# A change to a kernel

A Trainium2 kernel in raw Bass. Each change is traced through the code before it is run; then its result is given, and at the end why.

## The inputs

From the reference program:

~~~python
kernel_name = 'mk_macaron_d2_jaxref_r8_13ceb9'
~~~

The reference program's inputs, by name, type and shape:

~~~text
L0_attn_x: float32 [8, 256, 128]
L0_attn_w_qkv: float32 [384, 128]
L0_attn_b_qkv: float32 [384]
L0_attn_w_lepe: float32 [128, 1, 3]
L0_attn_b_lepe: float32 [128]
L0_ffn_router_w: float32 [64, 128]
L0_ffn_w_gate: float32 [64, 128, 96]
L0_ffn_w_up: float32 [64, 128, 96]
L0_ffn_w_down: float32 [64, 96, 128]
L0_ffn_ws_gate_up: float32 [128, 192]
L0_ffn_ws_down: float32 [96, 128]
L1_attn_Wq: float32 [128, 1024]
L1_attn_bq: float32 [1024]
L1_attn_Wk: float32 [128, 1024]
L1_attn_Wv: float32 [128, 1024]
L1_attn_Wproj: float32 [1024, 128]
L1_attn_bproj: float32 [128]
L1_attn_Wr: float32 [128, 160]
L1_attn_br: float32 [160]
L1_attn_b_nd: float32 [10, 128]
L1_ffn_Wg: float32 [128, 8]
L1_ffn_bg: float32 [8]
L1_ffn_W1: float32 [8, 128, 512]
L1_ffn_b1: float32 [8, 512]
L1_ffn_W2: float32 [8, 512, 128]
L1_ffn_b2: float32 [8, 128]
~~~

## The kernel

This version passes the check below. Parts that the changes do not touch are left out, as marked.

~~~python
from contextlib import ExitStack
import numpy as np
import concourse.bass as bass
from concourse import mybir
F32 = mybir.dt.float32
BF16 = mybir.dt.bfloat16
I32 = mybir.dt.int32
F32R = mybir.dt.float32r
ALU = mybir.AluOpType
ACT = mybir.ActivationFunctionType
AX = mybir.AxisListType
ds = bass.ds
P = 128
BATCH = 8
SEQ = 256
TOKENS = BATCH * SEQ
TILES = TOKENS // P
BLOCK = 512
EPS = 1e-5
E0, TOP0, F0, CAPACITY = 64, 8, 96, 64
E1, F1 = 8, 512
FC1 = F1 // P
class Chain:
    def __init__(self, sem, start=0):
        self.sem, self.n = sem, start
    def on(self, ins):
        self.n += 1
        ins.then_inc(self.sem, 1)
        return self.n
class Core:
    def __init__(self, nc, ctx):
        self.nc, self.ctx = nc, ctx
        self.stage_sems = []
        self.indirect_sems = [ctx.enter_context(nc.semaphore(f"indirect{i}")) for i in range(8)]
        self.indirect_counts = [0] * 8
    def sem(self, name):
        s = self.ctx.enter_context(self.nc.semaphore(name))
        self.stage_sems.append(s)
        return s
    def indirect(self, totals):
        own = [(self.indirect_sems[i], self.indirect_counts[i]) for i in range(len(totals))]
        for i, n in enumerate(totals):
            self.indirect_counts[i] += n
        return own
def wait_sent(eng, sent, n):
    sem, before = sent
    eng.wait_ge(sem, before + n)
def bcast(ap, n):
    return ap.unsqueeze(len(ap.shape)).to_broadcast(list(ap.shape) + [n])
def constants(core):
    nc, ctx = core.nc, core.ctx
    core.x = ctx.enter_context(nc.sbuf_tensor("x", [P, TILES, P], F32))
    core.ident = ctx.enter_context(nc.sbuf_tensor("ident", [P, P], F32))
    core.identb = ctx.enter_context(nc.sbuf_tensor("identb", [P, P], BF16))
    core.tri = ctx.enter_context(nc.sbuf_tensor("tri", [P, P], BF16))
    core.ones = ctx.enter_context(nc.sbuf_tensor("ones", [P, P], BF16))
    core.psum = ctx.enter_context(nc.psum_tensor("psum", [P, 8, 512], F32))
    core.bank = [core.psum[:, i, :] for i in range(8)]
    core.const_filled = core.sem("const_filled")
    core.const_ready = core.sem("const_ready")
    def pool(eng):
        eng.memset(core.ident[:, :], 0.0).then_inc(core.const_filled, 1)
        eng.memset(core.identb[:, :], 0.0).then_inc(core.const_filled, 1)
        eng.memset(core.tri[:, :], 1.0).then_inc(core.const_filled, 1)
        eng.memset(core.ones[:, :], 1.0).then_inc(core.const_ready, 1)
        eng.wait_ge(core.const_filled, 3)
        for m in (core.ident, core.identb):
            eng.affine_select(out=m[:, :], in_=m[:, :], compare_op=ALU.not_equal, fill=1.0,
                              base=0, pattern=[[-1, P]], channel_multiplier=1).then_inc(core.const_ready, 1)
        eng.affine_select(out=core.tri[:, :], in_=core.tri[:, :], compare_op=ALU.is_ge, fill=0.0,
                          base=0, pattern=[[1, P]], channel_multiplier=-1).then_inc(core.const_ready, 1)
    return pool
class LayerNorm:
    def __init__(self, core, ctx, name, xn=None):
        nc = core.nc
        self.core = core
        sb = lambda n, s, d=F32: ctx.enter_context(nc.sbuf_tensor(f"{name}_{n}", s, d))
        self.xn = sb("xn", [P, TILES, P]) if xn is None else xn
        self.xnT = sb("xnT", [P, TOKENS])
# ... lines 80 to 92 left out
    def vector(self, dve):
        c = Chain(self.chain)
        def step(ins):
            dve.wait_ge(c.sem, c.on(ins))
# ... lines 97 to 107 left out
        step(dve.tensor_tensor(t, rstd, rstd, ALU.mult))
        step(dve.tensor_tensor(t, t, ve, ALU.mult))
        step(dve.tensor_scalar(t, t, -0.5, 1.5, ALU.mult, ALU.add))
        step(dve.tensor_tensor(rstd, rstd, t, ALU.mult))
        for t in range(TILES):
            dve.tensor_scalar(self.xn[:, t, :], x[:, t, :], self.mean_var[:, t, 0:1], self.rstd[:, t:t + 1],
                              ALU.subtract, ALU.mult).then_inc(self.xn_ready, 1)
    def tensor(self, pe):
        for t in range(TILES):
            pe.wait_ge(self.xn_ready, t + 1)
            last = pe.transpose(self.ps[t // 4][:, P * (t % 4):P * (t % 4) + P], self.xn[:, t, :],
                                self.core.ident[:, :])
            if t % 4 == 3:
                last.then_inc(self.turned, 1)
    def scalar(self, act):
        act.wait_ge(self.var_ready, 1)
        act.activation(self.std[:, :], self.ve[:, :], ACT.Sqrt).then_inc(self.std_ready, 1)
        for q in range(4):
            act.wait_ge(self.turned, q + 1)
            act.activation(self.xnT[:, 512 * q:512 * q + 512], self.ps[q][:, :], ACT.Copy).then_inc(self.xnT_ready, 1)
# ... lines 128 to 133 left out
    pe.matmul(out, lhs[1], rhs[0], start=start, stop=False)
    pe.matmul(out, lhs[0], rhs[1], start=False, stop=False)
    return pe.matmul(out, lhs[0], rhs[0], start=False, stop=stop)
def mixture_one(core, name, ctx, w):
    nc = core.nc
# ... lines 139 to 151 stand in the diff
    rows = sb("rows", [P, K, TILES, ROW])
    ln = LayerNorm(core, ctx, name, xn=rows[:, 0, :, 0:P])
    empty = sb("empty", [P, ROW])
    wg = sb("wg", [P, E1])
    bg = sb("bg", [P, E1])
    logit = sb("logit", [P, TILES, 2 * E1])
    top = sb("top", [P, TILES, 8])
    repl = sb("repl", [P, TILES, 2 * E1])
    taken = sb("taken", [P, TILES, E1])
    sel = sb("sel", [P, TILES, E1], BF16)
    chosen = sb("chosen", [P, E1], BF16)
    chosen_f = sb("chosen_f", [P, E1])
    lower = sb("lower", [P, E1, E1])
    fill = sb("fill", [P, E1])
    cmp = sb("cmp", [P, E1, E1])
    tiles_of = sb("tiles_of", [P, E1])
# ... lines 168 to 177 stand in the diff
    lowp = sb("lowp", [P, TILES])
    slot = sb("slot", [P, K, TILES], I32)
    most = sb("most", [P, TILES])
    ex = sb("ex", [P, TILES, E1])
    total = sb("total", [P, TILES])
# ... lines 183 to 196 stand in the diff
    ps_logit = bank[7].rearrange("p (a n) -> p a n", a=4)
    ps_rank = bank[4][:, 0:P]
    ps_count = bank[5][:, 0:E1]
    sem = lambda n: core.sem(f"{name}_{n}")
    loaded = sem("loaded")
    empty_filled = sem("empty_filled")
    numbered = sem("numbered")
    lower_filled = sem("lower_filled")
    lower_ready = sem("lower_ready")
# ... lines 206 to 211 left out
    chosen_ready = sem("chosen_ready")
    ranked = sem("ranked")
    counted = sem("counted")
    experts_ready = sem("experts_ready")
# ... lines 216 to 223 stand in the diff
    h_done = sem("h_done")
    relu_done = sem("relu_done")
    y_done = sem("y_done")
    y_ready = sem("y_ready")
    back_loaded = [sem(f"back_loaded{i}") for i in range(4)]
    def sync(sp):
        sp.dma_start(wg[:, :], w["Wg"]).then_inc(loaded, 16)
        sp.dma_start(bg[:, :], w["bg"].unsqueeze(0).to_broadcast([P, E1])).then_inc(loaded, 16)
        sp.wait_ge(empty_filled, 2)
# ... lines 233 to 259 stand in the diff
    def gpsimd(pool):
        pool.memset(empty[:, 0:P], 0.0).then_inc(empty_filled, 1)
        pool.iota(empty[:, P:ROW].bitcast(I32), [[0, ROW - P]], base=NOWHERE, channel_multiplier=0).then_inc(empty_filled, 1)
        pool.iota(rows[:, :, :, P:P + 1].rearrange("p k t n -> p k (t n)").bitcast(I32), [[1, K], [K, TILES]], base=0,
                  channel_multiplier=K * TILES).then_inc(numbered, 1)
        pool.memset(rows[:, :, :, P + 1:ROW], 0.0).then_inc(numbered, 1)
        pool.memset(logit[:, :, E1:2 * E1], ABSENT).then_inc(absent_filled, 1)
        pool.memset(lower[:, :, :], 1.0).then_inc(lower_filled, 1)
        pool.iota(fill[:, :], [[SLOTS, E1]], base=0, channel_multiplier=0,
# ... lines 269 to 274 stand in the diff
        pool.wait_ge(emptied, 16)
        pool.wait_ge(numbered, 2)
        pool.wait_ge(rows_doubled, 1)
        pool.wait_ge(slots_ready, 2)
        for k in range(K):
            for t in range(TILES):
                pool.indirect_dma_start(slots_dram[:, :], bass.IndirectOffsetOnAxis(ap=slot[:, k, t:t + 1], axis=0),
                                        rows[:, k, t, :], None, bounds_check=PASSES * SLOTS - 1,
# ... lines 283 to 293 stand in the diff
        for q in range(4):
            pe.wait_ge(ln.xnT_ready, q + 1)
            for i in range(4 * q, 4 * q + 4):
                last = pe.matmul(ps_logit[:, i // 4, E1 * (i % 4):E1 * (i % 4) + E1], ln.xnT[:, P * i:P * i + P],
                                 wg[:, :], start=True, stop=True)
# ... lines 299 to 304 stand in the diff
                             stop=(d == TILES - 1), skip_group_check=True)
# ... lines 306 to 334 stand in the diff
            if i + 1 < PASSES:
                turn(i + 1)
            hidden(i)
            if i >= 1:
                down(i - 1)
        down(PASSES - 1)
    def scalar(act):
        ln.scalar(act)
        act.wait_ge(ln.xn_ready, TILES)
# ... lines 344 to 357 stand in the diff
        def step(ins):
            dve.wait_ge(c_.sem, c_.on(ins))
        def over_tiles(ap):
            return ap.unsqueeze(1).to_broadcast([P, TILES, E1])
        dve.wait_ge(logits_done, 1)
        dve.wait_ge(absent_filled, 1)
        step(dve.tensor_tensor(logit[:, :, 0:E1].rearrange("p (a b) e -> p a b e", b=4),
                               ps_logit[:, :, 0:4 * E1].rearrange("p a (b e) -> p a b e", b=4),
                               bg[:, :].unsqueeze(1).unsqueeze(1).to_broadcast([P, 4, 4, E1]), ALU.add))
# ... lines 367 to 370 left out
        step(dve.memset(top[:, :, K:8], ABSENT))
        for t in range(TILES):
            last = dve.match_replace(repl[:, t, :], top[:, t, :], logit[:, t, :], TAKEN)
        step(last)
        dve.tensor_scalar(sel[:, :, :], repl[:, :, 0:E1], 1.0e38, None, ALU.is_gt).then_inc(sel_ready, 1)
        step(dve.tensor_scalar(taken[:, :, :], repl[:, :, 0:E1], 1.0e38, None, ALU.is_gt))
        step(dve.tensor_reduce(chosen_f[:, :], taken[:, :, :].rearrange("p t e -> p e t"), AX.X, ALU.add))
# ... lines 378 to 384 stand in the diff
        step(dve.tensor_tensor(cmp[:, :, :], lower[:, :, :], tiles_of[:, :].unsqueeze(1).to_broadcast([P, E1, E1]),
                               ALU.mult))
        step(dve.tensor_reduce(first_tile[:, :], cmp[:, :, :], AX.X, ALU.add))
        step(dve.tensor_scalar(offset[:, :], first_tile[:, :], float(SLOTS), None, ALU.mult))
        dve.wait_ge(ranked, 1)
        step(dve.tensor_tensor(place[:, :, :], ps_rank.rearrange("p (t e) -> p t e", e=E1), over_tiles(offset[:, :]),
                               ALU.add))
        step(dve.tensor_tensor(place[:, :, :], place[:, :, :], taken[:, :, :], ALU.mult))
        dve.tensor_reduce(both[:, :], place[:, :, :], AX.X, ALU.add)
        step(dve.tensor_reduce(high[:, :], place[:, :, :], AX.X, ALU.max))
        dve.tensor_scalar(slot[:, 1, :], high[:, :], -1.0, None, ALU.add).then_inc(slots_ready, 1)
        step(dve.tensor_tensor(lowp[:, :], both[:, :], high[:, :], ALU.subtract))
# ... lines 397 to 405 stand in the diff
        step(dve.tensor_reduce(den[:, :], ex[:, :, :], AX.X, ALU.add))
# ... lines 407 to 436 stand in the diff
                for t in range(4 * q, 4 * q + 4):
                    last = dve.scalar_tensor_tensor(core.x[:, t, :], back[:, t, k, :], weight[:, k, t:t + 1],
                                                    core.x[:, t, :], ALU.mult, ALU.add)
                step(last)
    return dict(sync=sync, gpsimd=gpsimd, tensor=tensor, scalar=scalar, vector=vector)
def mixture_zero(core, name, ctx, w):
    nc = core.nc
    sb = lambda n, s, d=F32: ctx.enter_context(nc.sbuf_tensor(f"{name}_{n}", s, d))
    ln = LayerNorm(core, ctx, name)
    bank = core.bank
# ... lines 447 to 449 left out
    WSLOTS = 10
    QUADS = E0 // WE
    CE = BLOCK // CAPACITY
# ... lines 453 to 461 left out
    ex = sb("ex", [P, TILES, E0])
# ... lines 463 to 465 left out
    base = sb("base", [P, TILES, E0])
# ... lines 467 to 471 left out
    count = sb("count", [1, 1], I32)
    zeros = sb("zeros", [P, BLOCK], BF16)
# ... lines 474 to 477 left out
    S = sb("S", [P, RING, BLOCK], BF16)
# ... lines 479 to 481 left out
    act_s = sb("act_s", [F0, 2, BLOCK])
    hT = sb("hT", [F0, 2, BLOCK])
# ... lines 484 to 489 left out
    ST = sb("ST", [P, RING, BLOCK])
    summed = sb("summed", [P, P])
    sem = lambda n: core.sem(f"{name}_{n}")
# ... lines 493 to 501 left out
    weights_ready = sem("weights_ready")
    rounded = sem("rounded")
    cut = sem("cut")
# ... lines 505 to 514 left out
    w_loaded = [sem(f"w_loaded{i}") for i in range(WSLOTS)]
# ... lines 516 to 520 left out
    y_done = sem("y_done")
# ... lines 522 to 540 left out
    def sync(sp):
# ... lines 542 to 544 left out
        sp.dma_start(number[:, :], w["slot_number"].unsqueeze(0).to_broadcast([P, CAPACITY])).then_inc(loaded, 16)
        for q in range(QUADS):
            s = q % WSLOTS
            if q >= WSLOTS:
                sp.wait_ge(y_done, q - WSLOTS + 1)
            sp.dma_start(wgu[s][:, :, :], w["gate_up"][:, WE * q:WE * q + WE, :]).then_inc(w_loaded[s], 16)
            sp.dma_start(wd[s][:, :, :], w["down"][:, WE * q:WE * q + WE, :]).then_inc(w_loaded[s], 16)
    def gpsimd(pool):
        pool.memset(zeros[:, :], 0.0).then_inc(filled, 1)
        pool.memset(place[:, TILES, :], 0.0).then_inc(filled, 1)
        for i, (value, rest, parts) in enumerate(three_parts):
            for k, (full, out) in enumerate(((value, rest), (rest, parts[2]))):
                pool.wait_ge(rounded, 2 * i + (k + 1))
                pool.tensor_tensor(out, full, parts[k], ALU.subtract).then_inc(cut, 1)
# ... lines 559 to 562 left out
    def tensor(pe):
# ... lines 564 to 571 left out
        def shared(q):
            gate, up = bank[2 * (q % 2)], bank[2 * (q % 2) + 1]
            xq = ln.xnT[:, BLOCK * q:BLOCK * q + BLOCK]
            if q >= 2:
                pe.wait_ge(sh_added, q - 1)
            pe.matmul(gate[0:F0, :], wsgu[:, 0:F0], xq, start=True, stop=True)
            pe.matmul(up[0:F0, :], wsgu[:, F0:2 * F0], xq, start=True, stop=True).then_inc(sh_gu, 1)
        def shared_out(q):
            pe.wait_ge(sh_h, q + 1)
            for t in range(4):
                last = pe.matmul(bank[2 * (q % 2)][:, P * t:P * t + P], hT[:, q % 2, P * t:P * t + P], wsd[:, :],
# ... lines 583 to 590 left out
        for h in range(2):
            m = mask[:, 8 * h:8 * h + 8, :].rearrange("p t e -> p (t e)")
            pe.matmul(bank[4 + h], core.tri[:, :], m, start=True, stop=True)
            last = pe.matmul(bank[6 + h], core.ones[:, :], m, start=True, stop=True)
# ... lines 595 to 602 left out
        n = pe.value_load(count[0:1, 0:1], min_val=1, max_val=TILES)
# ... lines 604 to 606 left out
        for half in range(2):
# ... lines 608 to 612 left out
            with pe.Fori(0, n) as t:
                for k in range(HALF):
                    pe.wait_ge(s_made[half], t * HALF + (k + 1))
                    for i in range(3):
                        pe.matmul(bank[k], xpart[:, i, ds(t, 1), :].rearrange("p t n -> p (t n)"), S[:, k, :],
                                  start=False, stop=False, skip_group_check=True)
                    for j in range(WP):
                        p = (half * HALF + k) * WP + j
                        rhs = wpart[:, ds(t, 1), 2 * p:2 * p + 2, :].rearrange("p t e i -> p (t e i)")
# ... lines 622 to 628 left out
        def gate_up(q):
            s = q % WSLOTS
            pe.wait_ge(w_loaded[s], 32 * (q // WSLOTS + 1))
# ... lines 632 to 639 left out
        def turn_hidden(q):
# ... lines 641 to 643 left out
            for j in range(2):
                last = pe.transpose(turned_bank(q)[:, P * j:P * j + P], hidden[:, q % 2, j, :], core.ident[:, :])
            last.then_inc(h_turned, 1)
        def down(q):
# ... lines 648 to 657 left out
            last.then_inc(y_done, 1)
# ... lines 659 to 696 left out
    def scalar(act):
        def copy(out, in_):
            return act.activation(out, in_, ACT.Copy)
# ... lines 700 to 703 left out
        act.activation(ex[:, :, :], ex[:, :, :], ACT.Exp).then_inc(exp_done, 1)
# ... lines 705 to 709 left out
        for q in range(4):
# ... lines 711 to 714 left out
            if q == 1:
                round_part(0, 1)
                act.wait_ge(weights_ready, 1)
# ... lines 718 to 721 left out
        n = act.value_load(count[0:1, 0:1], min_val=1, max_val=TILES)
        for k in range(2 * HALF):
            act.wait_ge(gathered, k + 1)
            act.activation(XT[:, BLOCK * k:BLOCK * k + BLOCK], bank[k % HALF], ACT.Copy).then_inc(xt_ready, 1)
# ... lines 726 to 738 left out
        with act.Fori(0, n) as t:
            for k in range(CHUNKS):
                act.wait_ge(c_turned, t * CHUNKS + (k + RING + 1))
                act.wait_ge(combined, t * CHUNKS + (k + 1))
                copy(ST[:, k % RING, :].bitcast(F32R), bank[k % RING].bitcast(BF16)[:, 0:BLOCK]).then_inc(st_ready, 1)
    def vector(dve):
        ln.vector(dve)
        c = Chain(chain)
        def step(ins):
            dve.wait_ge(c.sem, c.on(ins))
        def shared_hidden(q):
# ... lines 750 to 752 left out
            dve.tensor_tensor(hT[:, q % 2, :], act_s[:, q % 2, :], bank[2 * (q % 2) + 1][0:F0, :],
                              ALU.mult).then_inc(sh_h, 1)
        def shared_add(q):
            dve.wait_ge(sh_y, q + 1)
            xq = core.x[:, 4 * q:4 * q + 4, :]
            dve.scalar_tensor_tensor(xq, bank[2 * (q % 2)].rearrange("p (t n) -> p t n", n=P), 0.5, xq,
                                     ALU.mult, ALU.add).then_inc(sh_added, 1)
        most, den = (col[:, i, :] for i in range(2))
        dve.wait_ge(logits_done, 1)
        for h in range(2):
            lg = bank[4 + h].rearrange("p (t e) -> p t e", e=E0)
            step(dve.tensor_reduce(most[:, 8 * h:8 * h + 8], lg, AX.X, ALU.max))
            step(dve.tensor_tensor(ex[:, 8 * h:8 * h + 8, :], lg, bcast(most[:, 8 * h:8 * h + 8], E0), ALU.subtract))
        dve.sem_inc(shifted, 1)
        dve.wait_ge(exp_done, 1)
        for i in range(TILES):
            last = dve.max(top[:, i, :], ex[:, i, :])
        step(last)
        shared_hidden(0)
        for i in range(TILES):
            last = dve.match_replace(repl[:, i, :], top[:, i, :], ex[:, i, :], -1.0)
# ... lines 774 to 778 left out
        step(dve.scalar_tensor_tensor(weight[:, :, :], repl[:, :, :], 0.0, ex[:, :, :], ALU.is_lt, ALU.mult))
        step(dve.tensor_reduce(den, top[:, :, :], AX.X, ALU.add))
        step(dve.reciprocal(den, den))
        step(dve.tensor_scalar(den, den, 0.5, None, ALU.mult))
        step(dve.tensor_tensor(weight[:, :, :], weight[:, :, :], bcast(den, E0), ALU.mult))
        dve.sem_inc(weights_ready, 1)
# ... lines 785 to 787 left out
        step(dve.memset(base[:, 0, :], 0.0))
        for i in range(TILES - 1):
            tot = bank[6 + i // 8][:, E0 * (i % 8):E0 * (i % 8) + E0]
            step(dve.tensor_tensor(base[:, i + 1, :], base[:, i, :], tot, ALU.add))
        step(dve.tensor_reduce(room[:, 0, :], base[0:1, :, :], AX.X, ALU.min))
        step(dve.tensor_scalar(room[:, 1, :], room[:, 0, :], float(CAPACITY), None, ALU.is_lt))
        step(dve.tensor_reduce(count_f[:, :], room[:, 1, :], AX.X, ALU.add))
# ... lines 795 to 797 left out
        for h in range(2):
            cum = bank[4 + h].rearrange("p (t e) -> p t e", e=E0)
            bh = base[:, 8 * h:8 * h + 8, :]
            step(dve.tensor_tensor(bh, bh, cum, ALU.add))
        step(dve.scalar_tensor_tensor(base[:, :, :], base[:, :, :], float(CAPACITY), base[:, :, :], ALU.is_le, ALU.mult))
        step(dve.tensor_tensor(place[:, 0:TILES, :], base[:, :, :], mask[:, :, :], ALU.mult))
# ... lines 804 to 806 left out
        n = dve.value_load(count[0:1, 0:1], min_val=1, max_val=TILES)
        def make_chunk(t, k, slot):
            return dve.tensor_tensor(S[:, slot, :].rearrange("p (t e n) -> p t e n", t=1, n=CAPACITY),
                                     bcast(place[:, ds(t, 1), CE * k:CE * k + CE], CAPACITY),
                                     number[:, :].unsqueeze(1).unsqueeze(1).to_broadcast([P, 1, CE, CAPACITY]),
                                     ALU.is_equal)
# ... lines 813 to 820 left out
        step(dve.tensor_reduce(wboth[:, :, :], bank[4][:, 0:6 * PAIRS].rearrange("p (q e i) -> p q e i", e=2, i=3),
                               AX.X, ALU.add))
# ... lines 823 to 827 left out
        def take_hidden(q):
# ... lines 829 to 831 left out
            dve.tensor_tensor(hidden[:, q % 2, :, :], gate[:, q % 2, :, :], gate_up_bank(q)[:, :, F0:2 * F0],
                              ALU.mult).then_inc(h_ready, 1)
        def take_turned(q):
            dve.wait_ge(h_turned, q + 1)
            if q >= 2:
                dve.wait_ge(y_done, q - 1)
            dve.tensor_copy(hiddenT[:, q % 2, :], turned_bank(q)).then_inc(hT_ready, 1)
        def take_outputs(g):
            dve.wait_ge(y_done, 2 * g + 2)
# ... lines 841 to 843 left out
            dve.tensor_tensor(ys_group(g), y_bank(g).rearrange("p (q n) -> p q n", n=P), bcast(wslot[:, p], P),
                              ALU.mult).then_inc(ys_ready, 1)
# ... lines 846 to 856 left out
        with dve.Fori(0, n) as t:
# ... lines 858 to 862 left out
            dve.tensor_reduce(summed[:, :], bank[6][:, 0:2 * P].rearrange("p (i n) -> p n i", i=2), AX.X,
                              ALU.add).then_inc(sum_read, 1)
            dve.wait_ge(sum_read, t + 2)
            xt = core.x[:, ds(t, 1), :].rearrange("p t n -> p (t n)")
# ... lines 867 to 872 left out
def attention_zero(core, name, ctx, w):
    nc = core.nc
    sb = lambda n, s, d=F32: ctx.enter_context(nc.sbuf_tensor(f"{name}_{n}", s, d))
    ln = LayerNorm(core, ctx, name)
    bank = core.bank
    SCALE = float(1.0 / np.sqrt(D0))
# ... lines 879 to 892 left out
    vT = sb("vT", [P, BLOCK])
    lT = sb("lT", [P, TOKENS])
# ... lines 895 to 941 left out
    def sync(sp):
        sp.dma_start(wqkv[:, :, :], w["w_qkv"]).then_inc(loaded, 16)
        sp.dma_start(bqkv[:, :, :], w["b_qkv"].unsqueeze(0).to_broadcast([P, 3, P])).then_inc(loaded, 16)
# ... lines 945 to 949 left out
    def gpsimd(pool):
# ... lines 951 to 959 left out
        pool.affine_select(out=select[:, :, :], in_=select[:, :, :], compare_op=ALU.not_equal, fill=1.0, base=0,
                           pattern=[[-1, H0], [0, P]], channel_multiplier=1).then_inc(filled, 1)
        pool.wait_ge(filled, 8)
        pool.affine_select(out=select[:, :, :], in_=select[:, :, :], compare_op=ALU.not_equal, fill=1.0, base=-H0,
                           pattern=[[-1, H0], [0, P]], channel_multiplier=1).then_inc(consts, 1)
# ... lines 965 to 980 left out
    def stack_batch(copy, b):
        s = b % 2
        t = slice(2 * b, 2 * b + 2)
        for a, copies in enumerate((
# ... lines 985 to 987 left out
            for i, slots in copies:
# ... lines 989 to 991 left out
                last = copy(dst, src.unsqueeze(2).to_broadcast([P, 2 * H0, n, D0]))
# ... lines 993 to 1002 left out
    def tensor(pe):
# ... lines 1004 to 1042 left out
        def turn_out(b, s, g, following=False):
# ... lines 1044 to 1049 left out
            for qt in range(2):
                last = pe.transpose(bank[7][:, P * qt:P * qt + P], OT[:, g % 2, P * qt:P * qt + P], core.ident[:, :])
            last.then_inc(o_turned, 1)
        def turn_convolution(b, s):
            pe.wait_ge(o_added, b * 4 + 1)
            pe.wait_ge(v_staged, b + 1)
            for qt in range(2):
                last = pe.transpose(bank[7][:, P * qt:P * qt + P], lTs[s][:, P * qt:P * qt + P], core.ident[:, :])
# ... lines 1058 to 1092 left out
        for q in range(4):
# ... lines 1094 to 1104 left out
            pe.matmul(bank[7], wqkv[:, 2, :], ln.xnT[:, BLOCK * q:BLOCK * q + BLOCK],
# ... lines 1106 to 1131 left out
    def scalar(act):
        def copy(out, in_):
            return act.activation(out, in_, ACT.Copy)
# ... lines 1135 to 1151 left out
        for q in range(4):
# ... lines 1153 to 1158 left out
            act.activation(part[0][:, :, 4 * q:4 * q + 4, :], z[:, :, :, :], ACT.Copy).then_inc(rounded, 1)
            act.wait_ge(rest_ready, 2 * q + 1)
            act.activation(part[1][:, :, 4 * q:4 * q + 4, :], rest[:, :, :, :], ACT.Copy).then_inc(rounded, 1)
# ... lines 1162 to 1173 left out
    def vector(dve):
        ln.vector(dve)
        c = Chain(chain)
        def step(ins):
            dve.wait_ge(c.sem, c.on(ins))
        dve.wait_ge(loaded, 7 * 16)
        for q in range(4):
# ... lines 1181 to 1183 left out
            for i in range(2):
                step(dve.tensor_tensor(z[:, i, :, :], bank[4 + i].rearrange("p (t n) -> p t n", n=P),
                                       bqkv[:, i, :].unsqueeze(1).to_broadcast([P, 4, P]), ALU.add))
# ... lines 1187 to 1242 left out
        def finish_group(b, s, g):
# ... lines 1244 to 1247 left out
            dve.tensor_tensor(attn[:, :, :, :], o[:, :, :, 0:D0], bcast(rden[:, :, :], D0), ALU.mult).then_inc(o_scaled, 1)
# ... lines 1249 to 1284 left out
RH = 8
ZW = 3 * SPAN
MASKED = 1e9
def attention_one(core, name, ctx, w):
    nc = core.nc
    sb = lambda n, s, d=F32: ctx.enter_context(nc.sbuf_tensor(f"{name}_{n}", s, d))
    ln = LayerNorm(core, ctx, name)
    bank = core.bank
    RSCALE = float(D1) ** -0.5
    GH = RH // 2
# ... lines 1295 to 1314 left out
    SLOTS = 4
# ... lines 1316 to 1324 left out
    flat = X1[0][:, :, :].rearrange("p h n -> p (h n)")
# ... lines 1326 to 1343 left out
    x_turned = [[core.sem(f"{name}_x_turned{i}{c}") for c in range(2)] for i in range(2)]
# ... lines 1345 to 1372 left out
    def sync(sp):
# ... lines 1374 to 1378 left out
        sp.dma_start(bp_row[:, :], w["bproj"].unsqueeze(0).to_broadcast([P, P])).then_inc(loaded, 16)
# ... lines 1380 to 1387 left out
        for s in range(2):
            for q in range(2):
                rows = z[s][q].ap().rearrange("(p h n) -> p h n", h=H1, n=ZW)
                for side in ((2 * SPAN,), (0, 2 * SPAN))[q]:
                    sp.dma_start(rows[:, :, side:side + SPAN],
                                 pad[:, :].unsqueeze(1).to_broadcast([P, H1, SPAN])).then_inc(pads_written, 16)
        for b in range(BATCH):
            s = b % 2
            for c in range(2):
# ... lines 1397 to 1408 left out
                for q in range(2):
                    turned = bass.AP(z[s][q], RH * c * ZW + 2 * SPAN - 1 - SPAN * q,
                                     [[H1 * ZW - 1, P], [ZW, RH], [1, SPAN * (q + 1)]])
                    sp.dma_start((X0, X1)[q][s][:, heads, :], turned).then_inc(x_turned[s][c], 16)
    def gpsimd(pool):
# ... lines 1414 to 1420 left out
        def split(b):
            if b >= 2:
                pool.wait_ge(piece_done, (b - 1) * PIECES)
            full, high, rest = ln.xnT[:, SEQ * b:SEQ * b + SEQ], xs[0][:, b % 2, :], xs[1][:, b % 2, :]
            high_part(pool.tensor_copy, high, full).then_inc(xs_high, 1)
            pool.wait_ge(xs_high, b + 1)
            rest_part(pool, rest, full, high).then_inc(xs_ready, 1)
# ... lines 1428 to 1435 left out
    def normalise(eng, b, h):
# ... lines 1437 to 1440 left out
        eng.tensor_scalar(pr[:, o, P:3 * P], pr[:, o, P:3 * P], rinv[:, o, 1:2], None, ALU.mult).then_inc(pn_ready, 1)
# ... lines 1442 to 1553 left out
    def store_piece(eng, is_act, b, kind):
# ... lines 1555 to 1564 left out
        elif which == "G":
# ... lines 1566 to 1568 left out
            first = RH * c + GH * half
# ... lines 1570 to 1584 left out
    def scalar(act):
# ... lines 1586 to 1588 left out
        for raw, parts in cuts:
            high_part(lambda out, in_: act.activation(out, in_, ACT.Copy), parts[0], raw).then_inc(w_high, 1)
        act.wait_ge(prep, 2)
        def probabilities(n):
            o = n % SLOTS
            act.wait_ge(l_ready, n + 1)
            if n >= SLOTS:
                act.wait_ge(p_turned, n - SLOTS + 1)
# ... lines 1597 to 1600 left out
        def take_turned(n):
# ... lines 1602 to 1604 left out
            act.activation(PT[:, n % TSLOTS, :], bank[2 + n % 2][:, 0:3 * P], ACT.Copy).then_inc(pT_ready, 1)
        def take_values(m):
# ... lines 1607 to 1610 left out
            act.activation(AT[:, c, :], bank[4 + 3 * (c % 2)][:, 0:SEQ], ACT.Copy).then_inc(aT_ready, 1)
# ... lines 1612 to 1625 left out
    def vector(dve):
        ln.vector(dve)
        dve.wait_ge(loaded, LOADS * 16)
        dve.tensor_scalar(bq[:, 1, :], bq[:, 0, :], -RSCALE, None, ALU.mult).then_inc(prep, 1)
# ... lines 1630 to 1633 left out
        dve.tensor_tensor(core.x[:, :, :], core.x[:, :, :],
                          bp_row[:, :].unsqueeze(1).to_broadcast([P, TILES, P]), ALU.add).then_inc(prep, 1)
        dve.wait_ge(prep, 2)
        def logits(b, h):
# ... lines 1638 to 1640 left out
            if n >= SLOTS:
                dve.wait_ge(p_ready, n - SLOTS + 1)
            if h % RH == 0:
                dve.wait_ge(x_turned[s][h // RH], 32 * (b // 2 + 1))
# ... lines 1645 to 1649 left out
        def invert(b, h):
            n = b * H1 + h
            dve.wait_ge(p_ready, n + 1)
            if POOL_NORMALISES and n >= SLOTS:
                dve.wait_ge(pn_ready, n - SLOTS + 1)
            dve.reciprocal(rinv[:, n % SLOTS, :], sums[:, n % SLOTS, :]).then_inc(inv_ready, 1)
# ... lines 1656 to 1677 left out
        core = Core(nc, ctx)
# ... lines 1679 to 1737 left out
    step = np.exp(np.arange(0, D0, 2, dtype=np.float32) * np.float32(-np.log(10000.0) / D0))
# ... lines 1739 to 1774 left out
~~~

## The check

Each version is built for the chip and then run in the instruction-level simulator with its race detector on. The run must end, and the outputs must be finite and agree with the reference within bounds. A version can fail by a data race, a semaphore race, a deadlock, NaN or inf, wrong values, a read of memory that it has not written, or a refusal by the build. The simulator fills memory that was never written with NaN and refuses most reads of bytes that still belong to an earlier tile.

## Change 1, to the kernel above

~~~diff
--- before.py
+++ after.py
@@ -139,13 +139,13 @@
     sb = lambda n, s, d=F32: ctx.enter_context(nc.sbuf_tensor(f"{name}_{n}", s, d))
     bank = core.bank
     K = 2
-    SLOTS = 256
-    HALVES = SLOTS // P
+    SLOTS = P
     PASSES = K * TOKENS // SLOTS + E1 - 1
     ROW = 132
-    WBUF = 6
-    YBUF = 4
-    GROUPS = ((0, 1), (1, 4), (4, 12), (12, PASSES))
+    YBUF = 6
+    WBUF = 3
+    GROUPS = ((0, 2), (2, 8), (8, 22), (22, PASSES))
+    WARM = 18
     ABSENT = -3.0e38
     TAKEN = 3.0e38
     NOWHERE = 1 << 20
@@ -168,10 +168,13 @@
     first_tile = sb("first_tile", [P, E1])
     end_tile = sb("end_tile", [P, E1])
     offset = sb("offset", [P, E1])
-    tile_number = sb("tile_number", [1, PASSES])
-    tile_cmp = sb("tile_cmp", [1, PASSES, E1])
-    tile_sum = sb("tile_sum", [1, PASSES])
+    tile_number = sb("tile_number", [P, PASSES])
+    expert_number = sb("expert_number", [P, E1])
+    tile_cmp = sb("tile_cmp", [P, PASSES, E1])
+    tile_pick = sb("tile_pick", [P, PASSES, E1])
+    tile_sum = sb("tile_sum", [P, PASSES])
     tile_expert = sb("tile_expert", [1, PASSES], I32)
+    tile_bias = sb("tile_bias", [P, FC1, PASSES])
     place = sb("place", [P, TILES, E1])
     both = sb("both", [P, TILES])
     high = sb("high", [P, TILES])
@@ -183,14 +186,15 @@
     den = sb("den", [P, TILES])
     part = sb("part", [P, TILES, E1])
     weight = sb("weight", [P, K, TILES])
-    w1 = [sb(f"w1_{i}", [P, F1]) for i in range(WBUF)]
-    w2 = [sb(f"w2_{i}", [P, FC1, P]) for i in range(WBUF)]
-    b1 = [sb(f"b1_{i}", [P, FC1]) for i in range(WBUF)]
-    b2 = [sb(f"b2_{i}", [P, P]) for i in range(WBUF)]
-    xin = sb("xin", [P, PASSES * HALVES, ROW])
+    w12 = sb("w12", [P, E1, 2 * F1])
+    wt = [sb(f"wt{i}", [P, 2 * F1]) for i in range(WBUF)]
+    b1 = sb("b1", [P, E1, FC1])
+    b2 = sb("b2", [E1, P])
+    exT = sb("exT", [E1, TOKENS])
+    xin = sb("xin", [P, PASSES, ROW])
     xT = sb("xT", [P, 2, SLOTS])
     hT = sb("hT", [P, 2, FC1, SLOTS])
-    y = [sb(f"y{i}", [P, HALVES, P]) for i in range(YBUF)]
+    y = [sb(f"y{i}", [P, P]) for i in range(YBUF)]
     back = sb("back", [P, TILES, K, P])
     slots_dram = nc.dram_tensor(f"{name}_slots_dram", [PASSES * SLOTS, ROW], F32)
     back_dram = nc.dram_tensor(f"{name}_back_dram", [K * TOKENS, P], F32)
@@ -216,8 +220,15 @@
     slots_ready = sem("slots_ready")
     shifted = sem("shifted")
     exp_done = sem("exp_done")
-    rows_sent, *y_sent = core.indirect([16 * K * TILES] + [16 * HALVES * len(range(s, PASSES, YBUF)) for s in range(YBUF)])
-    w_loaded = [sem(f"w_loaded{i}") for i in range(WBUF)]
+    rows_sent, *y_sent = core.indirect([16 * K * TILES] + [16 * len(range(s, PASSES, YBUF)) for s in range(YBUF)])
+    w_loaded = sem("w_loaded")
+    weights_ready = sem("weights_ready")
+    copied = sem("copied")
+    ex_turned = sem("ex_turned")
+    exT_ready = sem("exT_ready")
+    b2_done = sem("b2_done")
+    b2_added = sem("b2_added")
+    bias_ready = sem("bias_ready")
     x_loaded = [sem(f"x_loaded{i}") for i in range(len(GROUPS))]
     x_turned = sem("x_turned")
     xT_ready = sem("xT_ready")
@@ -233,27 +244,18 @@
         per = PASSES * SLOTS // P
         sp.dma_start(slots_dram[:, :].rearrange("(p r) n -> p r n", p=P),
                      empty[:, :].unsqueeze(1).to_broadcast([P, per, ROW])).then_inc(emptied, 16)
-        sp.wait_ge(experts_ready, 1)
-        def weights(i):
-            s = i % WBUF
-            if i >= WBUF:
-                sp.wait_ge(y_ready, i - WBUF + 1)
-                sp.wait_ge(relu_done, FC1 * (i - WBUF + 1))
-            e = sp.value_load(tile_expert[0:1, i:i + 1], min_val=0, max_val=E1 - 1)
-            sp.dma_start(w1[s][:, :], w["W1"][ds(e, 1)].rearrange("a d f -> d (a f)")).then_inc(w_loaded[s], 16)
-            sp.dma_start(b1[s][:, :], w["b1"][:, ds(e, 1), :].rearrange("p a c -> p (a c)")).then_inc(w_loaded[s], 16)
-            sp.dma_start(w2[s][:, :, :], w["W2"][ds(e, 1)].rearrange("a (c p) d -> p (a c) d", p=P)).then_inc(w_loaded[s], 16)
-            sp.dma_start(b2[s][:, :], w["b2"][ds(e, 1), :].to_broadcast([P, P])).then_inc(w_loaded[s], 16)
-        for i in range(WBUF):
-            weights(i)
+        sp.dma_start(b1[:, :, :], w["b1"]).then_inc(w_loaded, 16)
+        sp.dma_start(b2[:, :], w["b2"]).then_inc(w_loaded, 16)
+        for e in range(E1):
+            sp.dma_start(w12[:, e, 0:F1], w["W1"][e]).then_inc(w_loaded, 16)
+            sp.dma_start(w12[:, e, F1:2 * F1].rearrange("p (c d) -> p c d", d=P),
+                         w["W2"][e].rearrange("(c p) d -> p c d", p=P)).then_inc(w_loaded, 16)
         wait_sent(sp, rows_sent, 16 * K * TILES)
         for g, (first, end) in enumerate(GROUPS):
-            sp.dma_start(xin[:, HALVES * first:HALVES * end, :], slots_dram[SLOTS * first:SLOTS * end, :]
+            sp.dma_start(xin[:, first:end, :], slots_dram[SLOTS * first:SLOTS * end, :]
                          .rearrange("(a p) n -> p a n", p=P)).then_inc(x_loaded[g], 16)
-        for i in range(WBUF, PASSES):
-            weights(i)
         for s in range(YBUF):
-            wait_sent(sp, y_sent[s], 16 * HALVES * len(range(s, PASSES, YBUF)))
+            wait_sent(sp, y_sent[s], 16 * len(range(s, PASSES, YBUF)))
         rows_back = back_dram[:, :].rearrange("(p t k) d -> p t k d", p=P, k=K)
         for q in range(4):
             sp.dma_start(back[:, 4 * q:4 * q + 4, :, :], rows_back[:, 4 * q:4 * q + 4, :, :]).then_inc(back_loaded[q], 16)
@@ -269,6 +271,8 @@
                   allow_small_or_imprecise_dtypes=True).then_inc(lower_ready, 1)
         pool.iota(tile_number[:, :], [[1, PASSES]], base=0, channel_multiplier=0,
                   allow_small_or_imprecise_dtypes=True).then_inc(lower_ready, 1)
+        pool.iota(expert_number[:, :], [[1, E1]], base=0, channel_multiplier=0,
+                  allow_small_or_imprecise_dtypes=True).then_inc(lower_ready, 1)
         pool.wait_ge(lower_filled, 1)
         pool.affine_select(out=lower[:, :, :], in_=lower[:, :, :], compare_op=ALU.is_gt, fill=0.0,
                            base=0, pattern=[[1, E1], [-1, E1]], channel_multiplier=0).then_inc(lower_ready, 1)
@@ -283,11 +287,10 @@
                                         oob_is_err=False).then_inc(rows_sent[0], 16)
         for i in range(PASSES):
             pool.wait_ge(y_ready, i + 1)
-            for a in range(HALVES):
-                pool.indirect_dma_start(back_dram[:, :],
-                                        bass.IndirectOffsetOnAxis(ap=xin[:, HALVES * i + a, P:P + 1].bitcast(I32), axis=0),
-                                        y[i % YBUF][:, a, :], None, bounds_check=K * TOKENS - 1,
-                                        oob_is_err=False).then_inc(y_sent[i % YBUF][0], 16)
+            pool.indirect_dma_start(back_dram[:, :],
+                                    bass.IndirectOffsetOnAxis(ap=xin[:, i, P:P + 1].bitcast(I32), axis=0),
+                                    y[i % YBUF][:, :], None, bounds_check=K * TOKENS - 1,
+                                    oob_is_err=False).then_inc(y_sent[i % YBUF][0], 16)
     def tensor(pe):
         ln.tensor(pe)
         pe.wait_ge(loaded, 32)
@@ -299,6 +302,7 @@
         last.then_inc(logits_done, 1)
         pe.wait_ge(sel_ready, 1)
         flat = sel[:, :, :].rearrange("p t e -> p (t e)")
+        sel_flat = flat.unsqueeze(1).to_broadcast([P, 4, P])
         pe.matmul(ps_rank, core.tri[:, :], flat, start=True, stop=False, skip_group_check=True)
         for d in range(1, TILES):
             last = pe.matmul(ps_rank[:, E1 * d:P], core.ones[:, :], flat[:, 0:E1 * (TILES - d)], start=False,
@@ -306,29 +310,45 @@
         last.then_inc(ranked, 1)
         pe.wait_ge(chosen_ready, 1)
         pe.matmul(ps_count, core.ones[:, :], chosen[:, :], start=True, stop=True).then_inc(counted, 1)
+        pe.wait_ge(weights_ready, 1)
+        for t in range(TILES):
+            last = pe.transpose(bank[t // 4][0:E1, P * (t % 4):P * (t % 4) + P], ex[:, t, :], core.ident[:, :])
+            if t % 4 == 3:
+                last.then_inc(ex_turned, 1)
+        pe.wait_ge(w_loaded, 16 * (2 + 2 * E1))
+        for q in range(4):
+            pe.wait_ge(exT_ready, q + 1)
+            for t in range(4 * q, 4 * q + 4):
+                last = pe.matmul(bank[q][:, P * (t % 4):P * (t % 4) + P], exT[:, P * t:P * t + P], b2[:, :], start=True,
+                                 stop=True)
+            last.then_inc(b2_done, 1)
+        wait_sent(pe, rows_sent, 16 * (K * TILES - 4))
+        for i in range(WARM):
+            pe.matmul(bank[4], core.ones[:, :], sel_flat, start=True, stop=True)
         def turn(i):
             pe.wait_ge(x_loaded[next(g for g, (_, end) in enumerate(GROUPS) if i < end)], 16)
             if i >= 2:
                 pe.wait_ge(xT_ready, i - 1)
-            for a in range(HALVES):
-                last = pe.transpose(bank[6 + i % 2][:, P * a:P * a + P], xin[:, HALVES * i + a, 0:P], core.ident[:, :])
-            last.then_inc(x_turned, 1)
+            pe.transpose(bank[6 + i % 2][:, 0:P], xin[:, i, 0:P], core.ident[:, :]).then_inc(x_turned, 1)
         def hidden(i):
-            pe.wait_ge(w_loaded[i % WBUF], 64 * (i // WBUF + 1))
             pe.wait_ge(xT_ready, i + 1)
+            pe.wait_ge(copied, i + 1)
+            if i < 2:
+                pe.wait_ge(b2_added, i + 1)
+            else:
+                pe.wait_ge(relu_done, FC1 * (i - 1))
             for c in range(FC1):
-                if i >= 2:
-                    pe.wait_ge(relu_done, FC1 * (i - 2) + (c // 2 * 2 + 2))
-                pe.matmul(bank[2 * (i % 2) + c // 2][:, SLOTS * (c % 2):SLOTS * (c % 2) + SLOTS],
-                          w1[i % WBUF][:, P * c:P * c + P], xT[:, i % 2, :], start=True, stop=True).then_inc(h_done, 1)
+                last = pe.matmul(bank[i % 2][:, P * c:P * c + P], wt[i % WBUF][:, P * c:P * c + P], xT[:, i % 2, :],
+                                 start=True, stop=True)
+            last.then_inc(h_done, 1)
         def down(i):
             if i >= 2:
                 pe.wait_ge(y_ready, i - 1)
-            pe.wait_ge(relu_done, FC1 * (i + 1))
-            for a in range(HALVES):
-                for c in range(FC1):
-                    last = pe.matmul(bank[4 + i % 2][:, P * a:P * a + P], hT[:, i % 2, c, P * a:P * a + P],
-                                     w2[i % WBUF][:, c, :], start=(c == 0), stop=(c == FC1 - 1))
+            for c in range(FC1):
+                pe.wait_ge(relu_done, FC1 * i + c + 1)
+                last = pe.matmul(bank[4 + i % 2][:, 0:P], hT[:, i % 2, c, :],
+                                 wt[i % WBUF][:, F1 + P * c:F1 + P * c + P],
+                                 start=(c == 0), stop=(c == FC1 - 1))
             last.then_inc(y_done, 1)
         turn(0)
         for i in range(PASSES):
@@ -344,14 +364,17 @@
         act.activation(rows[:, 1, :, 0:P], rows[:, 0, :, 0:P], ACT.Copy).then_inc(rows_doubled, 1)
         act.wait_ge(shifted, 1)
         act.activation(ex[:, :, :], ex[:, :, :], ACT.Exp).then_inc(exp_done, 1)
+        for q in range(4):
+            act.wait_ge(ex_turned, q + 1)
+            act.activation(exT[:, BLOCK * q:BLOCK * q + BLOCK], bank[q][0:E1, :], ACT.Copy).then_inc(exT_ready, 1)
+        act.wait_ge(bias_ready, 1)
         for i in range(PASSES):
-            act.wait_ge(w_loaded[i % WBUF], 64 * (i // WBUF + 1))
             if i >= 2:
                 act.wait_ge(y_done, i - 1)
+            act.wait_ge(h_done, i + 1)
             for c in range(FC1):
-                act.wait_ge(h_done, FC1 * i + (c // 2 * 2 + 2))
-                act.activation(hT[:, i % 2, c, :], bank[2 * (i % 2) + c // 2][:, SLOTS * (c % 2):SLOTS * (c % 2) + SLOTS],
-                               ACT.Relu, bias=b1[i % WBUF][:, c:c + 1]).then_inc(relu_done, 1)
+                act.activation(hT[:, i % 2, c, :], bank[i % 2][:, P * c:P * c + P], ACT.Relu,
+                               bias=tile_bias[:, c, i:i + 1]).then_inc(relu_done, 1)
     def vector(dve):
         ln.vector(dve)
         c_ = Chain(chain)
@@ -378,7 +401,7 @@
         dve.tensor_copy(chosen[:, :], chosen_f[:, :]).then_inc(chosen_ready, 1)
         dve.tensor_tensor(ex[:, :, :], logit[:, :, 0:E1], bcast(most[:, :], E1), ALU.subtract).then_inc(shifted, 1)
         dve.wait_ge(counted, 1)
-        dve.wait_ge(lower_ready, 3)
+        dve.wait_ge(lower_ready, 4)
         step(dve.tensor_tensor(cmp[:, :, :], bcast(ps_count, E1), fill[:, :].unsqueeze(1).to_broadcast([P, E1, E1]),
                                ALU.is_gt))
         step(dve.tensor_reduce(tiles_of[:, :], cmp[:, :, :], AX.X, ALU.add))
@@ -397,9 +420,10 @@
         dve.tensor_scalar(slot[:, 0, :], lowp[:, :], -1.0, None, ALU.add).then_inc(slots_ready, 1)
         step(dve.tensor_tensor(end_tile[:, :], first_tile[:, :], tiles_of[:, :], ALU.add))
         step(dve.tensor_tensor(tile_cmp[:, :, :], bcast(tile_number[:, :], E1),
-                               end_tile[0:1, :].unsqueeze(1).to_broadcast([1, PASSES, E1]), ALU.is_ge))
+                               end_tile[:, :].unsqueeze(1).to_broadcast([P, PASSES, E1]), ALU.is_ge))
         step(dve.tensor_reduce(tile_sum[:, :], tile_cmp[:, :, :], AX.X, ALU.add))
-        dve.tensor_scalar(tile_expert[:, :], tile_sum[:, :], float(E1 - 1), None, ALU.min).then_inc(experts_ready, 1)
+        step(dve.tensor_scalar(tile_sum[:, :], tile_sum[:, :], float(E1 - 1), None, ALU.min))
+        dve.tensor_copy(tile_expert[:, :], tile_sum[0:1, :]).then_inc(experts_ready, 1)
         dve.wait_ge(exp_done, 1)
         step(dve.tensor_reduce(total[:, :], ex[:, :, :], AX.X, ALU.add))
         step(dve.tensor_tensor(ex[:, :, :], ex[:, :, :], taken[:, :, :], ALU.mult))
@@ -407,30 +431,54 @@
         step(dve.scalar_tensor_tensor(den[:, :], total[:, :], 1e-9, den[:, :], ALU.mult, ALU.add))
         step(dve.reciprocal(den[:, :], den[:, :]))
         step(dve.tensor_scalar(den[:, :], den[:, :], 0.5, None, ALU.mult))
-        step(dve.tensor_tensor(ex[:, :, :], ex[:, :, :], bcast(den[:, :], E1), ALU.mult))
+        dve.tensor_tensor(ex[:, :, :], ex[:, :, :], bcast(den[:, :], E1), ALU.mult).then_inc(weights_ready, 1)
+        dve.wait_ge(weights_ready, 1)
         for k, where in ((1, high), (0, lowp)):
             step(dve.tensor_tensor(part[:, :, :], place[:, :, :], bcast(where[:, :], E1), ALU.is_equal))
             step(dve.tensor_tensor(part[:, :, :], part[:, :, :], ex[:, :, :], ALU.mult))
             step(dve.tensor_reduce(weight[:, k, :], part[:, :, :], AX.X, ALU.add))
+        step(dve.tensor_tensor(tile_cmp[:, :, :], bcast(tile_sum[:, :], E1),
+                               expert_number[:, :].unsqueeze(1).to_broadcast([P, PASSES, E1]), ALU.is_equal))
+        dve.wait_ge(w_loaded, 16 * (2 + 2 * E1))
+        for c in range(FC1):
+            step(dve.tensor_tensor(tile_pick[:, :, :], tile_cmp[:, :, :],
+                                   b1[:, :, c].unsqueeze(1).to_broadcast([P, PASSES, E1]), ALU.mult))
+            ins = dve.tensor_reduce(tile_bias[:, c, :], tile_pick[:, :, :], AX.X, ALU.add)
+            if c < FC1 - 1:
+                step(ins)
+        ins.then_inc(bias_ready, 1)
+        for q in range(4):
+            dve.wait_ge(b2_done, q + 1)
+            xq = core.x[:, 4 * q:4 * q + 4, :]
+            dve.tensor_tensor(xq, xq, bank[q].rearrange("p (t d) -> p t d", d=P), ALU.add).then_inc(b2_added, 1)
+        dve.wait_ge(experts_ready, 1)
+        expert = [dve.value_load(tile_expert[0:1, i:i + 1], min_val=0, max_val=E1 - 1) for i in range(PASSES)]
         def xT_out(i):
             dve.wait_ge(x_turned, i + 1)
             if i >= 2:
-                dve.wait_ge(h_done, FC1 * (i - 1))
+                dve.wait_ge(h_done, i - 1)
             dve.tensor_copy(xT[:, i % 2, :], bank[6 + i % 2][:, 0:SLOTS]).then_inc(xT_ready, 1)
         def y_out(i):
             dve.wait_ge(y_done, i + 1)
-            dve.wait_ge(w_loaded[i % WBUF], 64 * (i // WBUF + 1))
             if i >= YBUF:
-                wait_sent(dve, y_sent[i % YBUF], 16 * HALVES * (i // YBUF))
-            dve.tensor_tensor(y[i % YBUF][:, :, :], bank[4 + i % 2][:, 0:SLOTS].rearrange("p (a d) -> p a d", d=P),
-                              b2[i % WBUF][:, :].unsqueeze(1).to_broadcast([P, HALVES, P]), ALU.add).then_inc(y_ready, 1)
+                wait_sent(dve, y_sent[i % YBUF], 16 * (i // YBUF))
+            dve.tensor_copy(y[i % YBUF][:, :], bank[4 + i % 2][:, 0:P]).then_inc(y_ready, 1)
+        def take_weights(i):
+            if i >= WBUF:
+                dve.wait_ge(y_done, i - WBUF + 1)
+            dve.tensor_copy(wt[i % WBUF][:, :], w12[:, ds(expert[i], 1), :].rearrange("p a n -> p (a n)")).then_inc(copied, 1)
+        for i in range(WBUF):
+            take_weights(i)
         xT_out(0)
         for i in range(PASSES):
             if i + 1 < PASSES:
                 xT_out(i + 1)
+            if i >= 1 and i - 1 + WBUF < PASSES:
+                take_weights(i - 1 + WBUF)
             if i >= 1:
                 y_out(i - 1)
         y_out(PASSES - 1)
+        dve.wait_ge(b2_added, 4)
         for q in range(4):
             dve.wait_ge(back_loaded[q], 16)
             for k in range(K):
~~~

### Trace

1. Hunks in diff order.
 - Constants: SLOTS 128, PASSES 39, YBUF 6, WBUF 3, four GROUPS, WARM 18.
 - Tile tables: `tile_number`, `tile_cmp` and `tile_sum` widen to 128 partitions; `expert_number`, `tile_pick`, `tile_bias` are new.
 - Buffers: `w12` holds all experts, `wt` three copies, plus `b1`, `b2`, `exT`; `xin`, `xT`, `hT`, `y` are resized.
 - Semaphores: one `w_loaded`, new ones for weights, transposes and bias; `y_sent` has six slots.
 - sync: all weights loaded up front.
 - gpsimd: one more iota, one scatter per pass.
 - tensor: transposes of `ex`, `b2` matmuls in banks 0 to 3, warm matmuls in bank 4, new hidden and down.
 - scalar: `exT` copies, relu with `tile_bias`.
 - vector: bias pick, `b2` add into `core.x`, 39 `value_load`s, `take_weights`.

2. Sizes. PASSES is 2*2048/128 + 7 = 39, and GROUPS end at 39. Weights, inputs, activations and `y` took 24576+96+3072+24288+2048+8192+4096 = 66368 bytes per partition. They now take 32768+12288+128+512+8192+20592+1024+4096+3072 = 82672. The tile tables add under 3 KiB. With `rows` 16896, `back` 16384, `x` 8192, `xnT` 8192 and small tiles, the printed total is near 145 KiB against about 208. Space closes.

3. Does the tile count survive SLOTS = 128? `fill` is `[[SLOTS, E1]]`, so 0, 128, ..., 896, and `cmp` counts the entries below the expert's count. The result tops out at 8 tiles, or 1024 tokens, where the earlier text reached 2048. The mean load is 4096/8 = 512. An expert holding more than half the tokens would go wrong; the inputs are not printed, so this stays a small risk.

4. Are the new operands written first? `lower_ready` gets `fill`, `tile_number`, `expert_number` and the select: four, and `dve.wait_ge(lower_ready, 4)` matches. `w_loaded` gets 2 + 16 loads, 288, and both waits ask 16*(2+16) = 288, the whole total. `tile_expert` is copied from `tile_sum[0:1, :]` and `experts_ready` is awaited before `value_load`. `tile_bias` is finished by `bias_ready` before any relu. `b1` was already sliced as `[:, e, :]` in DRAM, so its shape agrees. All 39 loaded values are live together on one engine; the register limit is not printed, and the Trainium skill does not say.

5. Banks 0 to 3. Could the `ex` transposes meet the normalisation copies? The tensor queue has waited `ln.xnT_ready` up to 4 in the logits loop, so those reads are over. Trip q = 0: four transposes fill bank 0, `ex_turned` 1, the scalar engine copies [8, 512], `exT_ready` 1, then matmuls refill bank 0 and `b2_done` 1 releases the add. The last trip, q = 3, is the same with 4. `hidden(0)` and `hidden(1)` wait `b2_added` 1 and 2 before writing banks 0 and 1. No two engines meet in a bank.

6. Bank 4 and the warm matmuls. `ps_rank` lives in bank 4, and `place` is read from it in a stepped instruction before `weights_ready`. The tensor queue waits `weights_ready` first, so the 18 warm writes follow the read. `down(0)` overwrites with `start=(c == 0)` on the same engine. Bank 5's count is read earlier still, which clears it also.

7. Values. `ex` is masked, normalised and multiplied by 0.5 before `weights_ready`, so `ex @ b2` equals the bias formerly carried in `y` times `weight`. The `core.x` adds finish at `dve.wait_ge(b2_added, 4)` before the final accumulation reads them.

8. Pass loop. Pass 0: copies 0, 1, 2 give `copied` 3; `hidden(0)` needs 1. Pass 20: `hidden(20)` needs `copied` 21, and the vector queue issued `take_weights(21)` in trip 19; that copy waited `y_done` 19, which is `down(18)`, the last reader of slot 0. It also needs `relu_done` 76, passes 0 to 18, so bank 0 is drained. `xT_out(20)` waits `h_done` 19, which is `hidden(18)`. Pass 38: `take_weights(38)` comes at trip 36 with `y_done` 36, before `y_out(35)`. `down(38)` needs `y_ready` 37, from `y_out(36)` in trip 37. There is no cycle.

9. Output slots. For i = 6, `wait_sent(dve, y_sent[0], 16)` asks for the one earlier send of slot 0, and no second send is outstanding there. One `rows_sent` and six `y_sent` semaphores use 7 of 8. Each wait can be met only one way.

10. The new wait on `rows_sent`. The line is `wait_sent(pe, rows_sent, 16 * (K * TILES - 4))`, 16*28 = 448. Gpsimd issues 32 scatters in the k and t loops, each `.then_inc(rows_sent[0], 16)`, with no wait between them, so the total is 512. Which increments make 448? The Trainium skill says two DMAs through the same engine are not ordered at completion, and that with several in flight on one semaphore later ones' early increments can fill the count. Any part of scatters 28 to 31 may therefore stand in for an earlier one. The wait has no unique set of increments behind it.

11. Does a later line close it? The warm matmuls read only `ones` and `sel`, so no data depends on 448, and `wait_sent(sp, rows_sent, 16 * K * TILES)` asks for all 512 before `xin` is read. The values are safe, but the wait itself can be met by different increments. The other printed DMA waits traced here ask for a full count of what is in flight.

12. Weighing. Banks, buffers, counts and loop order close. The expert limit and the registers rest on unseen facts. The partial wait of 448 among 32 unordered scatters exists on every schedule and fits a semaphore race, unless the detector takes one queue's completions as ordered. If it does, the riskiest access would be the `wt` refill, closed by `y_done`. The forecast is a semaphore race at the warm-up wait.

Verdict before the run: it fails with a semaphore race (chance of passing: 45 in 100).

### Result

The version failed with a data race.

~~~text
RaceCondition: Single-core race (core 0)
WRITE(f1_slots_dram) without proper synchronization with prior op WRITE(f1_slots_dram) that updates indirect0 to 16, but this WRITE only waited on indirect0 >= 0. Both are SDMA packets (numbered per (queue, engine) ring, over the whole run, in the order their producers registered them): prior is packet #0 on SWDGE queue 0 (qPoolDynamic) engine 1; current is packet #15 on SWDGE queue 0 (qPoolDynamic) engine 14: different SDMA engines of one queue, and nothing but a waited semaphore orders packets across engines. Remedy: wait the earlier DMA's semaphore before issuing the later one, or keep ever [cut]
Prior Instruction I-924 :  PL DMACopy out=[dt.float32@f1_slots_dram_set:[[132, 4992], [1, 132]]] in=[dt.float32@f1_rows_set:[[4224, 128], [1, 132]], dt.int32@f1_slot_set:[[32, 128], [1, 1]], R[Pool_val_4991_922]] queue=qPoolDynamic mode=Copy oob_is_err=False cce_op=AluOpType.bypass single_packet=False ant_dge_precooked=False  update:S[indirect0]+=16
Current Instruction I-969 :  PL DMACopy out=[dt.float32@f1_slots_dram_set:[[132, 4992], [1, 132]]] in=[dt.float32@f1_rows_set+1980:[[4224, 128], [1, 132]], dt.int32@f1_slot_set+15:[[32, 128], [1, 1]], R[Pool_val_4991_967]] queue=qPoolDynamic mode=Copy oob_is_err=False cce_op=AluOpType.bypass single_packet=False ant_dge_precooked=False  update:S[indirect0]+=16
~~~

## Why change 1 failed

Another version passed the same check. Against the failing version (the hunks that bear on the fault; 2 others are left out):

~~~diff
--- before.py
+++ after.py
@@ -162,7 +163,9 @@
     chosen = sb("chosen", [P, E1], BF16)
     chosen_f = sb("chosen_f", [P, E1])
     lower = sb("lower", [P, E1, E1])
-    fill = sb("fill", [P, E1])
+    FULL = TOKENS // SLOTS
+    fill = sb("fill", [P, FULL])
+    full = sb("full", [P, E1, FULL])
     cmp = sb("cmp", [P, E1, E1])
     tiles_of = sb("tiles_of", [P, E1])
     first_tile = sb("first_tile", [P, E1])
@@ -220,7 +223,7 @@
     slots_ready = sem("slots_ready")
     shifted = sem("shifted")
     exp_done = sem("exp_done")
-    rows_sent, *y_sent = core.indirect([16 * K * TILES] + [16 * len(range(s, PASSES, YBUF)) for s in range(YBUF)])
+    rows_sent, last_sent, *y_sent = core.indirect([16 * (K * TILES - LAST), 16 * LAST] + [16 * len(range(s, PASSES, YBUF)) for s in range(YBUF)])
     w_loaded = sem("w_loaded")
     weights_ready = sem("weights_ready")
     copied = sem("copied")
@@ -267,7 +271,7 @@
         pool.memset(rows[:, :, :, P + 1:ROW], 0.0).then_inc(numbered, 1)
         pool.memset(logit[:, :, E1:2 * E1], ABSENT).then_inc(absent_filled, 1)
         pool.memset(lower[:, :, :], 1.0).then_inc(lower_filled, 1)
-        pool.iota(fill[:, :], [[SLOTS, E1]], base=0, channel_multiplier=0,
+        pool.iota(fill[:, :], [[SLOTS, FULL]], base=0, channel_multiplier=0,
                   allow_small_or_imprecise_dtypes=True).then_inc(lower_ready, 1)
         pool.iota(tile_number[:, :], [[1, PASSES]], base=0, channel_multiplier=0,
                   allow_small_or_imprecise_dtypes=True).then_inc(lower_ready, 1)
@@ -284,7 +288,8 @@
             for t in range(TILES):
                 pool.indirect_dma_start(slots_dram[:, :], bass.IndirectOffsetOnAxis(ap=slot[:, k, t:t + 1], axis=0),
                                         rows[:, k, t, :], None, bounds_check=PASSES * SLOTS - 1,
-                                        oob_is_err=False).then_inc(rows_sent[0], 16)
+                                        oob_is_err=False).then_inc(
+                                            (rows_sent if k * TILES + t < K * TILES - LAST else last_sent)[0], 16)
         for i in range(PASSES):
             pool.wait_ge(y_ready, i + 1)
             pool.indirect_dma_start(back_dram[:, :],
@@ -322,7 +327,7 @@
                 last = pe.matmul(bank[q][:, P * (t % 4):P * (t % 4) + P], exT[:, P * t:P * t + P], b2[:, :], start=True,
                                  stop=True)
             last.then_inc(b2_done, 1)
-        wait_sent(pe, rows_sent, 16 * (K * TILES - 4))
+        wait_sent(pe, rows_sent, 16 * (K * TILES - LAST))
         for i in range(WARM):
             pe.matmul(bank[4], core.ones[:, :], sel_flat, start=True, stop=True)
         def turn(i):
@@ -402,9 +407,9 @@
         dve.tensor_tensor(ex[:, :, :], logit[:, :, 0:E1], bcast(most[:, :], E1), ALU.subtract).then_inc(shifted, 1)
         dve.wait_ge(counted, 1)
         dve.wait_ge(lower_ready, 4)
-        step(dve.tensor_tensor(cmp[:, :, :], bcast(ps_count, E1), fill[:, :].unsqueeze(1).to_broadcast([P, E1, E1]),
-                               ALU.is_gt))
-        step(dve.tensor_reduce(tiles_of[:, :], cmp[:, :, :], AX.X, ALU.add))
+        step(dve.tensor_tensor(full[:, :, :], bcast(ps_count, FULL),
+                               fill[:, :].unsqueeze(1).to_broadcast([P, E1, FULL]), ALU.is_gt))
+        step(dve.tensor_reduce(tiles_of[:, :], full[:, :, :], AX.X, ALU.add))
         step(dve.tensor_tensor(cmp[:, :, :], lower[:, :, :], tiles_of[:, :].unsqueeze(1).to_broadcast([P, E1, E1]),
                                ALU.mult))
         step(dve.tensor_reduce(first_tile[:, :], cmp[:, :, :], AX.X, ALU.add))
~~~

The message reports two unordered writes to `slots_dram`: the scatter of `k` 0, tile 0 (I-924) and that of tile 15 (I-969, `slot` +15).

The cause is `SLOTS = P` with `fill` left as `[P, E1]`. `fill` becomes 0, 128, ..., 896, so `tiles_of` cannot exceed 8 tiles, or 1024 rows. An expert with more than 1024 tokens reaches the next expert's `offset`: rank 1025 there gets the same slot as rank 1 of the following expert. Ranks grow with the tile, so an early row and a late one meet, likely that pair here.

At `SLOTS = 256` eight thresholds cover 2048 tokens, all a token-per-expert count can reach. That protected the same unwaited scatters; since they passed, the check evidently compares the rows actually written.

The repair's `FULL = TOKENS // SLOTS` gives 16 thresholds, and `full` replaces `cmp` in the count. This cures it: the slots become distinct. Splitting the semaphore leaves I-924 and I-969 unordered.

A chip would be harmed. The Trainium skill's DMA page says nothing orders DMAs across engines, and in any order one token's row is overwritten. Not run.

The trace in hindsight. Step 3 went wrong. It found the cap, "8 tiles, or 1024 tokens", and then closed it as "a small risk" on the mean load of 512. The mean bounds nothing: the tokens with `wg` and `bg` decide the load, and one expert can hold up to `TOKENS`, 2048. Adding 1024 to an expert's `offset` shows the collision, and the unwaited scatters in the `k` and `t` loops turn it into a write race.

Step 12 ranked the 448 wait first. That wait is doubtful by the DMA page, but this run stopped elsewhere, so the check's view of it is not shown. The passing version lacks it: the last scatters increment `last_sent`, and the tensor queue waits for the full total of `rows_sent`.

Step 9's "Each wait can be met only one way" holds for the `y_sent` waits it traces, but not for the `rows_sent` wait of step 10. Step 8 mispairs a count: `copied` 21 comes from `take_weights(20)`, issued in trip 18 after `y_done` 18; `take_weights(21)` makes it 22. The order still holds.

To carry over. When a tile size shrinks, recompute the largest count that each threshold table sized by something else can represent, and compare it with the worst-case load, not the mean. Where the count sets scatter offsets, an overflow can appear as two DMA writes to one row.
